# A change to a kernel

A Trainium2 kernel in raw Bass. Each change is traced through the code before it is run; then its result is given, and at the end why.

## The inputs

From the reference program:

~~~python
kernel_name = 'mk_macaron_d1_jaxref_r8_efb70e'
_drawn_inputs = setup_inputs
def setup_inputs(seed: int=0):
    np.random.seed(seed)
    _w = jnp.asarray
    def _L0_attn_setup():
        import jax, jax.numpy as jnp
        import numpy as np
        B, S, D_IN, D_OUT = (4, 256, 128, 128)
        key = jax.random.key(seed)
        k1, k2, k3, k4 = jax.random.split(key, 4)
        scale = 1.0 / np.sqrt(D_IN)
        return {'x': jax.random.normal(k1, (B, S, D_IN), dtype=jnp.float32), 'W_q': jax.random.normal(k2, (D_IN, D_OUT), dtype=jnp.float32) * scale, 'W_k': jax.random.normal(k3, (D_IN, D_OUT), dtype=jnp.float32) * scale, 'W_v': jax.random.normal(k4, (D_IN, D_OUT), dtype=jnp.float32) * scale}
    _L0_attn_in = _L0_attn_setup()
    def _L0_ffn_setup():
        import jax, jax.numpy as jnp
        import numpy as np
        BLOCK = 16
        _GRID = jnp.array([0.0, 0.5, 1.0, 1.5, 2.0, 3.0, 4.0, 6.0], dtype=jnp.float32)
        _MID = jnp.array([0.25, 0.75, 1.25, 1.75, 2.5, 3.5, 5.0], dtype=jnp.float32)
        def fp4_quant_dequant(x):
            shape = x.shape
            xb = x.reshape(shape[:-1] + (shape[-1] // BLOCK, BLOCK))
            scale = jnp.max(jnp.abs(xb), axis=-1, keepdims=True) / 6.0
            scale = jnp.maximum(scale, jnp.float32(1e-12))
            xn = xb / scale
            idx = jnp.searchsorted(_MID, jnp.abs(xn))
            q = _GRID[idx] * jnp.sign(xn) * scale
            return q.reshape(shape)
        def fp4_linear(x, w):
            xq = fp4_quant_dequant(x)
            wq = fp4_quant_dequant(w)
            return jnp.einsum('bsk,nk->bsn', xq, wq)
        key = jax.random.key(seed)
        k1, k2, k3, k4 = jax.random.split(key, 4)
        H, I = (128, 352)
        x = jax.random.normal(k1, (4, 512, H), dtype=jnp.float32)
        w_gate = jax.random.normal(k2, (I, H), dtype=jnp.float32) * 0.02
        w_up = jax.random.normal(k3, (I, H), dtype=jnp.float32) * 0.02
        w_down = jax.random.normal(k4, (H, I), dtype=jnp.float32) * 0.02
        return {'x': x, 'w_gate': w_gate, 'w_up': w_up, 'w_down': w_down}
    _L0_ffn_in = _L0_ffn_setup()
    _d = {'L0_attn_x': _L0_attn_in['x'], 'L0_attn_W_q': _L0_attn_in['W_q'], 'L0_attn_W_k': _L0_attn_in['W_k'], 'L0_attn_W_v': _L0_attn_in['W_v'], 'L0_ffn_w_gate': _L0_ffn_in['w_gate'], 'L0_ffn_w_up': _L0_ffn_in['w_up'], 'L0_ffn_w_down': _L0_ffn_in['w_down']}
    _x0 = _d['L0_attn_x']
    _d['L0_attn_x'] = jax.random.normal(jax.random.fold_in(jax.random.key(seed), 1), (8, 512, 128), dtype=_x0.dtype)
    del _x0
    return _d
def setup_inputs(seed=0):
    import zlib
    import numpy as np
    out = dict(_drawn_inputs(seed))
    spreads = {}
    factors = {'L0_ffn_w_gate': 5.753, 'L0_ffn_w_up': 5.591, 'L0_ffn_w_down': 5.614}
    for name, (base, spread) in spreads.items():
        noise = np.random.default_rng([zlib.crc32(name.encode()), seed]).standard_normal(out[name].shape)
        drawn = base * np.exp(spread * noise) if base else spread * noise
        out[name] = jnp.asarray(drawn.astype(out[name].dtype))
    for name, factor in factors.items():
        out[name] = (out[name] * factor).astype(out[name].dtype)
    return out
~~~

## The kernel

This version passes the check below.

~~~python
from contextlib import ExitStack
import concourse.bass as bass
from concourse import mybir
F32 = mybir.dt.float32
BF16 = mybir.dt.bfloat16
ALU = mybir.AluOpType
ACT = mybir.ActivationFunctionType
AX = mybir.AxisListType
P = 128
BLOCK = 16
EPS = 1e-5
LEAST_SCALE = 1e-12
ROUND_SQUARE = 0.19 * 2.0 ** 22
ROUND_BASE = 1.125 * 2.0 ** 22
TIE_DOWN = 1.0 + 2.0 ** -21
def macaron_kernel(nc, x, W_q, W_k, W_v, w_gate, w_up, w_down, out):
    B, SEQ, D = x.shape
    F = w_gate.shape[0]
    T = SEQ // P
    NB = D // BLOCK
    FB = F // BLOCK
    FC = -(-F // P)
    FLAST = F - (FC - 1) * P
    WR = 88
    WC = F // WR
    PAIRS = 2
    assert D == P and T == 4 and WR * WC == F
    x_v = x.rearrange("b (t p) d -> p (b t) d", p=P)
    out_v = out.rearrange("b (t p) d -> p (b t) d", p=P)
    with ExitStack() as ctx:
        def sb(name, shape, dt=F32):
            return ctx.enter_context(nc.sbuf_tensor(name, shape, dt))
        def bank(name):
            return ctx.enter_context(nc.psum_tensor(name, [P, 512], F32))
        def sem(name):
            return ctx.enter_context(nc.semaphore(name))
        resid = sb("resid", [P, B * T, D])
        ident = sb("ident", [P, P])
        ident_b = sb("ident_b", [P, P], BF16)
        causal = sb("causal", [P, P], BF16)
        minus_half = sb("minus_half", [P, T])
        round_base = sb("round_base", [P, 1])
        w_raw = [sb("w_gate_raw", [P, WC * D]), sb("w_up_raw", [P, WC * D]), sb("w_down_raw", [P, F])]
        w_amax = sb("w_amax", [P, 3, WC * NB])
        w_nscale = sb("w_nscale", [P, 3, WC * NB])
        w_down_scale = sb("w_down_scale", [P, 3, WC * NB])
        w_inv = sb("w_inv", [P, 3, WC * NB])
        w_v = sb("w_v", [P, 3, 512])
        w_sq = sb("w_sq", [P, 3, 512], BF16)
        w_sum = sb("w_sum", [P, 3, 512])
        w_q4 = sb("w_q4", [P, 3, 512])
        wguT = sb("wguT", [P, 2, F])
        wdT = sb("wdT", [P, FC, D])
        qkv_raw = sb("qkv_raw", [P, 3, P])
        qkT = sb("qkT", [P, 2, P])
        w_qk = sb("w_qk", [P, P])
        w_v_sb = qkv_raw[:, 2, :]
        xn = sb("xn", [P, T, D])
        x_amax = sb("x_amax", [P, T * NB])
        x_nscale = sb("x_nscale", [P, T * NB])
        x_down_scale = sb("x_down_scale", [P, T * NB])
        x_inv = sb("x_inv", [P, T * NB])
        x_v4 = sb("x_v4", [P, T * D])
        x_sq = sb("x_sq", [P, T * D], BF16)
        x_sum = sb("x_sum", [P, T * D])
        x_ngrid = sb("x_ngrid", [P, T * D])
        xq = sb("xq", [P, 2, T, D])
        x_magic = sb("x_magic", [P, T * D])
        xqT = sb("xqT", [P, 2, T * P])
        sg = sb("sg", [P, 2, 2, F])
        hid = sb("hid", [P, 2, 2, F])
        h_amax = sb("h_amax", [P, 2, 2 * FB])
        h_down_scale = sb("h_down_scale", [P, 2, 2 * FB])
        h_nscale = sb("h_nscale", [P, 2, 2 * FB])
        h_inv = sb("h_inv", [P, 2, 2 * FB])
        h_v4 = sb("h_v4", [P, 2, 2 * F])
        h_sq = sb("h_sq", [P, 2, 2 * F], BF16)
        h_sum = sb("h_sum", [P, 2, 2 * F])
        h_ngrid = sb("h_ngrid", [P, 2, 2 * F])
        hq = sb("hq", [P, 2, 2, FC * P])
        hqT = sb("hqT", [P, 2, FC * P])
        mixed = sb("mixed", [P, T, P])
        an = sb("an", [P, T, D])
        anT = sb("anT", [P, 2, T * P])
        aqT = sb("aqT", [P, 2, T * P])
        av = sb("av", [P, 2, T, D])
        nmax = sb("nmax", [P, T])
        probs = sb("probs", [P, 2, T * P])
        rowsum = sb("rowsum", [P, 2, T])
        rinv = sb("rinv", [P, 2, T])
        probsT = sb("probsT", [P, 2, T * P])
        b_x = bank("b_x")
        b_g = ctx.enter_context(nc.psum_tensor("b_g", [P, 2, 512], F32))
        b_u = ctx.enter_context(nc.psum_tensor("b_u", [P, 2, 512], F32))
        b_t = ctx.enter_context(nc.psum_tensor("b_t", [P, 2, 512], F32))
        b_d = bank("b_d")
        s_x0 = sem("x0_loaded")
        s_x1 = sem("x1_loaded")
        s_x2 = sem("x_rest_loaded")
        s_w = [sem("w_gate_loaded"), sem("w_up_loaded"), sem("w_down_loaded")]
        s_wqkv = sem("wqkv_loaded")
        s_const = sem("constants_made")
        s_wzero = sem("w_raw_zeroed")
        s_wmath = sem("w_math")
        s_wround = sem("w_round_math")
        s_wv = sem("w_v_ready")
        s_wsq = sem("w_sq_ready")
        s_wq4 = sem("w_q4_ready")
        s_wT = sem("w_transposed")
        s_wcopy = sem("w_copied")
        s_qkT = sem("qk_transposed")
        s_qkTc = sem("qk_copied")
        s_qk = sem("w_qk_done")
        s_qkc = sem("w_qk_copied")
        s_xb = sem("x_scale_math")
        s_xscale = sem("x_scale_ready")
        s_xinv = sem("x_inv_ready")
        s_xv = sem("x_v4_ready")
        s_xsq = sem("x_sq_ready")
        s_xmagic = sem("x_magic_ready")
        s_xsum = sem("x_sum_done")
        s_xgrid = sem("x_grid_ready")
        s_xq = sem("xq_ready")
        s_xT = sem("x_transposed")
        s_xqT = sem("xqT_ready")
        s_gate = sem("gate_done")
        s_up = sem("up_done")
        s_silu = sem("silu_done")
        s_h = sem("hidden_done")
        s_hmath = sem("h_scale_math")
        s_hinv = sem("h_inv_ready")
        s_hns = sem("h_nscale_ready")
        s_hv = sem("h_v4_ready")
        s_hsq = sem("h_sq_ready")
        s_hsum = sem("h_sum_done")
        s_hgrid = sem("h_grid_ready")
        s_hq = sem("hq_ready")
        s_hT = sem("h_transposed")
        s_hqT = sem("hqT_ready")
        s_down = sem("down_done")
        s_ffn = sem("ffn_done")
        s_an = sem("an_ready")
        s_anT = sem("an_transposed")
        s_anTc = sem("anT_ready")
        s_aq = sem("q_done")
        s_aqT = sem("aqT_ready")
        s_avp = sem("v_done")
        s_av = sem("av_ready")
        s_sc = sem("scores_done")
        s_nmax = sem("nmax_ready")
        s_exp = sem("probs_ready")
        s_pT = sem("probs_transposed")
        s_pTc = sem("probsT_ready")
        s_o = sem("mixed_done")
        s_rinv = sem("rinv_ready")
        s_mixed = sem("mixed_scaled")
        s_att = sem("attention_done")
        s_out = sem("stored")
        class LayerNorm:
            def __init__(self, name, rows):
                self.rows = rows
                self.stats = sb(f"{name}_stats", [P, T, 6])
                self.mean_var = sb(f"{name}_mean_var", [P, T, 2])
                self.nmean = sb(f"{name}_nmean", [P, T])
                self.var_eps = sb(f"{name}_var_eps", [P, T])
                self.rstd = sb(f"{name}_rstd", [P, T])
                self.nmean_rstd = sb(f"{name}_nmean_rstd", [P, T])
                self.s_stats = sem(f"{name}_stats_done")
                self.s_mean_var = sem(f"{name}_mean_var_done")
                self.s_var = sem(f"{name}_var_ready")
                self.s_rstd = sem(f"{name}_rstd_math")
                self.s_rows = sem(f"{name}_rows_ready")
        ffn_norm = LayerNorm("ffn_norm", xn)
        att_norm = LayerNorm("att_norm", an)
        block = ctx.enter_context(nc.Block())
        def tiles(b, n=T):
            return resid[:, bass.ds(b * T, n), :]
        NONE = -10
        def steps(step, first, last):
            for k in range(first, last + 1):
                step(k, k)
        def loop(eng, step, first, last, unroll):
            with eng.Fori(first, last + 2 - unroll, unroll) as i:
                for u in range(unroll):
                    step(i + u, first + u)
        def run_layers(eng, first, attend, last, weights):
            for k in (-2, -1, 0):
                first(k, k)
                weights(k)
            steps(first, 1, 1)
            loop(eng, first, 2, B - 3, 2)
            attend(-2, -2, (0, 1, 2))
            steps(first, B - 2, B - 2)
            attend(-2, -2, (3,))
            attend(-1, -1, (0,))
            first(B - 1, B - 1, 0, (0, 1))
            attend(-1, -1, (1,))
            first(B - 1, B - 1, 0, (2,))
            attend(-1, -1, (2,))
            first(B, B, 0, (0, 1))
            attend(-1, -1, (3,))
            first(B, B, 0, (2,))
            attend(0, 0, (0,))
            first(B + 1, B + 1, 0, (0,))
            attend(0, 0, (1,))
            first(B + 1, B + 1, 0, (1, 2))
            attend(0, 0, (2, 3))
            steps(attend, 1, 1)
            loop(eng, attend, 2, B - 3, 2)
            last(-3, -3, 1, (0,))
            attend(B - 2, B - 2, (0,))
            last(-3, -3, 1, (1,))
            attend(B - 2, B - 2, (1,))
            last(-3, -3, 1, (2,))
            attend(B - 2, B - 2, (2, 3))
            last(-2, -2, 1, (0,))
            attend(B - 1, B - 1, (0,))
            last(-2, -2, 1, (1,))
            attend(B - 1, B - 1, (1,))
            last(-2, -2, 1, (2,))
            attend(B - 1, B - 1, (2,))
            last(-1, -1, 1, (0,))
            attend(B - 1, B - 1, (3,))
            last(-1, -1, 1, (1,))
            attend(B, B, (0, 1, 2))
            last(-1, -1, 1, (2,))
            attend(B, B, (3,))
            last(0, 0, 1)
            last(1, 1, None)
            loop(eng, last, 2, B - 3, 2)
            steps(last, B - 2, B + 1)
        def seq(k):
            return 0 <= k < B
        def pair(k):
            return 0 <= k < PAIRS * B
        @block.sync
        def _(sp):
            sp.dma_start(resid[:, 0:T, :], x_v[:, 0:T, :]).then_inc(s_x0, 16)
            sp.wait_ge(s_wzero, 2)
            sp.dma_start(w_raw[0][0:WR, :].rearrange("p (c k) -> p c k", c=WC),
                         w_gate.rearrange("(c p) k -> p c k", p=WR)).then_inc(s_w[0], 16)
            sp.dma_start(w_raw[1][0:WR, :].rearrange("p (c k) -> p c k", c=WC),
                         w_up.rearrange("(c p) k -> p c k", p=WR)).then_inc(s_w[1], 16)
            sp.dma_start(resid[:, T:2 * T, :], x_v[:, T:2 * T, :]).then_inc(s_x1, 16)
            sp.dma_start(w_raw[2][:, :], w_down).then_inc(s_w[2], 16)
            sp.dma_start(resid[:, 2 * T:, :], x_v[:, 2 * T:, :]).then_inc(s_x2, 16)
            for n, w in enumerate((W_q, W_k, W_v)):
                sp.dma_start(qkv_raw[:, n, :], w).then_inc(s_wqkv, 16)
            with sp.Fori(0, B) as b:
                sp.wait_ge(s_ffn, b + B + 1)
                sp.dma_start(out_v[:, bass.ds(b * T, T), :], tiles(b)).then_inc(s_out, 16)
            sp.wait_ge(s_out, 16 * B)
        @block.gpsimd
        def _(pool):
            g = nc.gpsimd
            g.memset(w_raw[0][:, :], 0.0).then_inc(s_wzero, 1)
            g.memset(w_raw[1][:, :], 0.0).then_inc(s_wzero, 1)
            g.memset(minus_half[:, :], -0.5).then_inc(s_const, 1)
            g.memset(round_base[:, :], ROUND_BASE).then_inc(s_const, 1)
            g.memset(ident[:, :], 0.0).then_inc(s_const, 1)
            g.memset(ident_b[:, :], 0.0).then_inc(s_const, 1)
            g.memset(causal[:, :], 0.0).then_inc(s_const, 1)
            g.memset(hq[:, :, :, F:], 0.0).then_inc(s_const, 1)
            pool.wait_ge(s_const, 6)
            for m in (ident, ident_b):
                g.affine_select(out=m[:, :], in_=m[:, :], compare_op=ALU.not_equal, fill=1.0, base=0,
                                pattern=[[-1, P]], channel_multiplier=1).then_inc(s_const, 1)
            g.affine_select(out=causal[:, :], in_=causal[:, :], compare_op=ALU.is_ge, fill=-3.0e38, base=0,
                            pattern=[[-1, P]], channel_multiplier=1).then_inc(s_const, 1)
            def inv_std(norm, n, start):
                pool.wait_ge(norm.s_var, n + 1)
                if not start:
                    pool.wait_ge(norm.s_rows, n)
                g.tensor_tensor(norm.rstd[:, :], norm.var_eps[:, :], minus_half[:, :],
                                ALU.pow).then_inc(norm.s_rstd, 1)
                pool.wait_ge(norm.s_rstd, 2 * n + 1)
                g.tensor_tensor(norm.nmean_rstd[:, :], norm.nmean[:, :], norm.rstd[:, :],
                                ALU.mult).then_inc(norm.s_rstd, 1)
            def x_quotient(n):
                pool.wait_ge(s_xinv, n + 1)
                g.tensor_tensor(x_v4[:, :].rearrange("p (n k) -> p n k", k=BLOCK),
                                xn[:, :, :].rearrange("p t (n k) -> p (t n) k", k=BLOCK),
                                x_inv[:, :].unsqueeze(2).to_broadcast([P, T * NB, BLOCK]),
                                ALU.mult).then_inc(s_xv, 1)
            def x_add_magic(n):
                pool.wait_ge(s_xmagic, n + 1)
                pool.wait_ge(s_xgrid, n)
                g.tensor_tensor(x_sum[:, :], x_magic[:, :], x_v4[:, :], ALU.add).then_inc(s_xsum, 1)
            def x_rescale(n, par, start):
                pool.wait_ge(s_xgrid, n + 1)
                pool.wait_ge(s_xscale, n + 1)
                if not start:
                    pool.wait_ge(s_xT, n - 1)
                g.tensor_tensor(xq[:, par, :, :].rearrange("p t (n k) -> p (t n) k", k=BLOCK),
                                x_ngrid[:, :].rearrange("p (n k) -> p n k", k=BLOCK),
                                x_nscale[:, :].unsqueeze(2).to_broadcast([P, T * NB, BLOCK]),
                                ALU.mult).then_inc(s_xq, 1)
            def h_quotient(n, j):
                pool.wait_ge(s_hinv, n + 1)
                g.tensor_tensor(h_v4[:, j, :].rearrange("p (n k) -> p n k", k=BLOCK),
                                hid[:, j, :, :].rearrange("p t (n k) -> p (t n) k", k=BLOCK),
                                h_inv[:, j, :].unsqueeze(2).to_broadcast([P, 2 * FB, BLOCK]),
                                ALU.mult).then_inc(s_hv, 1)
            def h_rescale(n, j, start):
                pool.wait_ge(s_hgrid, n + 1)
                pool.wait_ge(s_hns, n + 1)
                if not start:
                    pool.wait_ge(s_hT, 2 * n - 2)
                for t in range(2):
                    last = g.tensor_tensor(hq[:, j, t, 0:F].rearrange("p (n k) -> p n k", k=BLOCK),
                                           h_ngrid[:, j, t * F:(t + 1) * F].rearrange("p (n k) -> p n k", k=BLOCK),
                                           h_nscale[:, j, t * FB:(t + 1) * FB].unsqueeze(2)
                                           .to_broadcast([P, FB, BLOCK]), ALU.mult)
                last.then_inc(s_hq, 1)
            def ffn(base):
                def step(b, k, lead=0, parts=(0, 1, 2)):
                    n = base + b
                    xn_, xk = n + (lead or 0), k + lead if lead is not None else NONE
                    if 0 in parts:
                        if pair(2 * k - 3):
                            h_rescale(2 * n - 3, 1, base == 0 and k == 2)
                        if seq(xk + 1):
                            x_quotient(xn_ + 1)
                        if pair(2 * k - 1):
                            h_quotient(2 * n - 1, 1)
                    if 1 in parts:
                        if seq(xk + 1):
                            x_add_magic(xn_ + 1)
                        if seq(xk + 2):
                            inv_std(ffn_norm, xn_ + 2, base == 0 and xk == -2)
                    if 2 in parts:
                        if pair(2 * k - 2):
                            h_rescale(2 * n - 2, 0, base == 0 and k == 1)
                        if seq(xk + 1):
                            x_rescale(xn_ + 1, (xk + 1) % 2, base == 0 and xk < 1)
                        if pair(2 * k):
                            h_quotient(2 * n, 0)
                return step
            def att_step(b, k, parts=range(T)):
                if seq(k + 2) and 1 in parts:
                    inv_std(att_norm, b + 2, k == -2)
                if seq(k - 1) and 3 in parts:
                    pool.wait_ge(s_mixed, b)
                    g.tensor_tensor(tiles(b - 1), tiles(b - 1), mixed[:, :, :], ALU.add).then_inc(s_att, 1)
            run_layers(pool, ffn(0), att_step, ffn(B), lambda k: None)
        @block.scalar
        def _(act):
            s = nc.scalar
            def w_square(m):
                act.wait_ge(s_wv, m + 1)
                n = F if m == 2 else WC * D
                s.activation(w_sq[:, m, 0:n], w_v[:, m, 0:n], ACT.Square, scale=ROUND_SQUARE ** 0.5).then_inc(s_wsq, 1)
            def w_copy(m):
                act.wait_ge(s_wT, m + 1)
                if m < 2:
                    s.activation(wguT[:, m, :], b_g[:, m, 0:F], ACT.Copy).then_inc(s_wcopy, 1)
                else:
                    s.activation(wdT[:, 0:FC - 1, :], b_t[:, 0, 0:(FC - 1) * P].rearrange("p (c n) -> p c n", n=P),
                                 ACT.Copy, scale=0.5).then_inc(s_wcopy, 1)
                    s.activation(wdT[0:FLAST, FC - 1, :], b_t[0:FLAST, 0, (FC - 1) * P:FC * P],
                                 ACT.Copy, scale=0.5).then_inc(s_wcopy, 1)
            def normalise(norm, n, b):
                act.wait_ge(norm.s_rstd, 2 * n + 2)
                for t in range(T):
                    last = s.activation(norm.rows[:, t, :], resid[:, bass.ds(b * T + t, 1), :], ACT.Identity,
                                        bias=norm.nmean_rstd[:, t:t + 1], scale=norm.rstd[:, t:t + 1])
                last.then_inc(norm.s_rows, 1)
            def x_scales(n):
                act.wait_ge(s_xb, 2 * n + 2)
                act.wait_ge(s_xq, n)
                s.activation(x_nscale[:, :], x_down_scale[:, :], ACT.Copy, scale=-1.0 / TIE_DOWN).then_inc(s_xscale, 1)
            def h_scales(n, j, start):
                act.wait_ge(s_hmath, 2 * n + 2)
                if not start:
                    act.wait_ge(s_hq, n - 1)
                s.activation(h_nscale[:, j, :], h_down_scale[:, j, :], ACT.Copy, scale=-1.0 / TIE_DOWN).then_inc(s_hns, 1)
            def x_square(n):
                act.wait_ge(s_xv, n + 1)
                s.activation(x_sq[:, :], x_v4[:, :], ACT.Square, scale=ROUND_SQUARE ** 0.5).then_inc(s_xsq, 1)
            def x_round_number(n):
                act.wait_ge(s_xsq, n + 1)
                act.wait_ge(s_xgrid, n)
                s.activation(x_magic[:, :], x_sq[:, :], ACT.Identity, bias=round_base[:, :]).then_inc(s_xmagic, 1)
            def x_copy(n, par, start):
                act.wait_ge(s_xT, n + 1)
                if not start:
                    act.wait_ge(s_up, 2 * n - 2)
                s.activation(xqT[:, par, :], b_x[:, :], ACT.Copy).then_inc(s_xqT, 1)
            def silu(n, j, start):
                act.wait_ge(s_gate, n + 1)
                if not start:
                    act.wait_ge(s_h, n - 1)
                s.activation(sg[:, j, :, :], b_g[:, :, 0:F], ACT.Silu).then_inc(s_silu, 1)
            def h_square(n, j):
                act.wait_ge(s_hv, n + 1)
                s.activation(h_sq[:, j, :], h_v4[:, j, :], ACT.Square, scale=ROUND_SQUARE ** 0.5).then_inc(s_hsq, 1)
            def h_copy(n, start):
                for t in range(2):
                    act.wait_ge(s_hT, 2 * n + t + 1)
                    if not start:
                        act.wait_ge(s_down, 2 * n - 1 + t)
                    s.activation(hqT[:, t, :], b_t[:, t, 0:FC * P], ACT.Copy).then_inc(s_hqT, 1)
            def ffn_finish(n, b):
                act.wait_ge(s_down, 4 * n + 4)
                s.activation(tiles(b), b_d[:, :].rearrange("p (t d) -> p t d", t=T), ACT.Copy).then_inc(s_ffn, 1)
            def ffn(base):
                def step(b, k, lead=0, parts=(0, 1, 2)):
                    g = base + b
                    gx, xk = g + (lead or 0), k + lead if lead is not None else NONE
                    start = base == 0
                    if 0 in parts:
                        if pair(2 * k - 1):
                            h_scales(2 * g - 1, 1, start and k == 1)
                        if seq(xk + 1):
                            x_scales(gx + 1)
                        if seq(k):
                            silu(2 * g, 0, start and k == 0)
                    if 1 in parts:
                        if seq(xk + 1):
                            x_square(gx + 1)
                            x_round_number(gx + 1)
                        if pair(2 * k - 3):
                            h_copy(2 * g - 3, False)
                        if pair(2 * k - 1):
                            h_square(2 * g - 1, 1)
                        if seq(k):
                            silu(2 * g + 1, 1, start and k == 0)
                    if 2 in parts:
                        if seq(xk + 2):
                            if xk >= -1:
                                act.wait_ge(s_xv, gx + 2)
                            normalise(ffn_norm, gx + 2, b + lead + 2)
                        if pair(2 * k - 3):
                            ffn_finish(g - 2, b - 2)
                        if seq(k):
                            h_scales(2 * g, 0, start and k == 0)
                        if pair(2 * k - 2):
                            h_copy(2 * g - 2, start and k == 1)
                        if seq(k + 1):
                            x_copy(g + 1, (k + 1) % 2, start and k < 1)
                        if seq(k):
                            h_square(2 * g, 0)
                return step
            def weights(k):
                if k == -2:
                    w_square(0)
                elif k == -1:
                    w_square(1)
                    w_copy(0)
                    w_copy(1)
                else:
                    w_square(2)
                    w_copy(2)
                    act.wait_ge(s_qkT, 1)
                    s.activation(qkT[:, :, :], b_d[:, 0:2 * P].rearrange("p (m n) -> p m n", n=P),
                                 ACT.Copy).then_inc(s_qkTc, 1)
                    act.wait_ge(s_qk, 1)
                    s.activation(w_qk[:, :], b_d[:, 0:P], ACT.Copy, scale=float(D) ** -0.5).then_inc(s_qkc, 1)
            def att_step(b, k, parts=range(T)):
                for i in parts:
                    n = 4 * b + i
                    if seq(k):
                        act.wait_ge(s_nmax, n + 1)
                        if k > 0 or i >= 2:
                            act.wait_ge(s_pT, n - 1)
                        if i == 0 and k >= 2:
                            act.wait_ge(s_rinv, b - 1)
                        w = (i + 1) * P
                        s.activation(probs[:, i % 2, 0:w], b_g[:, i % 2, 0:w], ACT.Exp, bias=nmax[:, i:i + 1],
                                     accum_out=rowsum[:, k % 2, i:i + 1]).then_inc(s_exp, 1)
                    if seq(k + 1):
                        nxt = (k + 1) % 2
                        if i == 0:
                            act.wait_ge(s_anT, b + 2)
                            if k >= 1:
                                act.wait_ge(s_sc, 4 * b)
                                act.wait_ge(s_avp, b)
                            s.activation(anT[:, nxt, :], b_x[:, :], ACT.Copy).then_inc(s_anTc, 1)
                        if i == 1:
                            act.wait_ge(s_aq, b + 2)
                            s.activation(aqT[:, nxt, :], b_x[:, :], ACT.Copy).then_inc(s_aqT, 1)
                        if i == 3:
                            act.wait_ge(s_avp, b + 2)
                            if k >= 1:
                                act.wait_ge(s_o, 4 * b)
                            s.activation(av[:, nxt, :, :], b_x[:, :].rearrange("p (t d) -> p t d", t=T),
                                         ACT.Copy).then_inc(s_av, 1)
                    if i == 2 and seq(k - 1):
                        par = (k - 1) % 2
                        act.wait_ge(s_o, 4 * b)
                        act.wait_ge(s_rinv, b)
                        act.wait_ge(s_att, b - 1)
                        for t in range(T):
                            last = s.activation(mixed[:, t, :], b_t[:, par, t * P:(t + 1) * P], ACT.Copy,
                                                scale=rinv[:, par, t:t + 1])
                        last.then_inc(s_mixed, 1)
            run_layers(act, ffn(0), att_step, ffn(B), weights)
        @block.vector
        def _(dve):
            v = nc.vector
            def blocks(ap):
                return ap.rearrange("p (n k) -> p n k", k=BLOCK)
            def spread(ap, n):
                return ap.unsqueeze(2).to_broadcast([P, n, BLOCK])
            def w_quantise(m):
                n = F if m == 2 else WC * D
                c = n // BLOCK
                dve.wait_ge(s_w[m], 16)
                v.tensor_reduce(w_amax[:, m, 0:c], blocks(w_raw[m][:, 0:n]), AX.X, ALU.max,
                                apply_absolute_value=True).then_inc(s_wmath, 1)
                dve.wait_ge(s_wmath, 3 * m + 1)
                v.tensor_scalar(w_down_scale[:, m, 0:c], w_amax[:, m, 0:c], TIE_DOWN / 6.0, LEAST_SCALE,
                                ALU.mult, ALU.max)
                v.tensor_scalar(w_nscale[:, m, 0:c], w_amax[:, m, 0:c], 1.0 / 6.0, LEAST_SCALE,
                                ALU.mult, ALU.max).then_inc(s_wmath, 1)
                dve.wait_ge(s_wmath, 3 * m + 2)
                v.reciprocal(w_inv[:, m, 0:c], w_down_scale[:, m, 0:c]).then_inc(s_wmath, 1)
                dve.wait_ge(s_wmath, 3 * m + 3)
                v.tensor_tensor(blocks(w_v[:, m, 0:n]), blocks(w_raw[m][:, 0:n]), spread(w_inv[:, m, 0:c], c),
                                ALU.mult).then_inc(s_wv, 1)
            def w_round(m):
                n = F if m == 2 else WC * D
                c = n // BLOCK
                dve.wait_ge(s_wsq, m + 1)
                v.scalar_tensor_tensor(w_sum[:, m, 0:n], w_sq[:, m, 0:n], ROUND_BASE, w_v[:, m, 0:n],
                                       ALU.add, ALU.add).then_inc(s_wround, 1)
                dve.wait_ge(s_wround, 2 * m + 1)
                v.scalar_tensor_tensor(w_v[:, m, 0:n], w_sq[:, m, 0:n], ROUND_BASE, w_sum[:, m, 0:n],
                                       ALU.add, ALU.subtract).then_inc(s_wround, 1)
                dve.wait_ge(s_wround, 2 * m + 2)
                v.scalar_tensor_tensor(blocks(w_q4[:, m, 0:n]), blocks(w_v[:, m, 0:n]), -1.0,
                                       spread(w_nscale[:, m, 0:c], c), ALU.mult, ALU.mult).then_inc(s_wq4, 1)
            def moments(norm, b):
                for t in range(T):
                    last = v.bn_stats(norm.stats[:, t, :], resid[:, bass.ds(b * T + t, 1), :])
                last.then_inc(norm.s_stats, 1)
            def mean_variance(norm):
                for t in range(T):
                    last = v.bn_aggr(norm.mean_var[:, t, :], norm.stats[:, t, :])
                last.then_inc(norm.s_mean_var, 1)
            def var_plus_eps(norm, n, start):
                dve.wait_ge(norm.s_mean_var, n + 1)
                if not start:
                    dve.wait_ge(norm.s_rstd, 2 * n)
                v.tensor_scalar(norm.nmean[:, :], norm.mean_var[:, :, 0], -1.0, None, ALU.mult)
                v.tensor_scalar(norm.var_eps[:, :], norm.mean_var[:, :, 1], EPS, None, ALU.add).then_inc(norm.s_var, 1)
            def x_largest(n):
                dve.wait_ge(ffn_norm.s_rows, n + 1)
                v.tensor_reduce(x_amax[:, :], xn[:, :, :].rearrange("p t (n k) -> p (t n) k", k=BLOCK), AX.X,
                                ALU.max, apply_absolute_value=True).then_inc(s_xb, 1)
            def x_down(n):
                dve.wait_ge(s_xb, 2 * n + 1)
                dve.wait_ge(s_xscale, n)
                v.tensor_scalar(x_down_scale[:, :], x_amax[:, :], TIE_DOWN / 6.0, LEAST_SCALE,
                                ALU.mult, ALU.max).then_inc(s_xb, 1)
            def x_inverse(n):
                dve.wait_ge(s_xb, 2 * n + 2)
                dve.wait_ge(s_xv, n)
                v.reciprocal(x_inv[:, :], x_down_scale[:, :]).then_inc(s_xinv, 1)
            def hidden(n, j):
                dve.wait_ge(s_silu, n + 1)
                dve.wait_ge(s_up, n + 1)
                v.tensor_tensor(hid[:, j, :, :], sg[:, j, :, :], b_u[:, :, 0:F], ALU.mult).then_inc(s_h, 1)
            def h_largest(n, j):
                dve.wait_ge(s_h, n + 1)
                v.tensor_reduce(h_amax[:, j, :], hid[:, j, :, :].rearrange("p t (n k) -> p (t n) k", k=BLOCK), AX.X,
                                ALU.max, apply_absolute_value=True).then_inc(s_hmath, 1)
            def h_down(n, j, start):
                dve.wait_ge(s_hmath, 2 * n + 1)
                if not start:
                    dve.wait_ge(s_hns, n - 1)
                v.tensor_scalar(h_down_scale[:, j, :], h_amax[:, j, :], TIE_DOWN / 6.0, LEAST_SCALE,
                                ALU.mult, ALU.max).then_inc(s_hmath, 1)
            def h_inverse(n, j, start):
                dve.wait_ge(s_hmath, 2 * n + 2)
                if not start:
                    dve.wait_ge(s_hv, n - 1)
                v.reciprocal(h_inv[:, j, :], h_down_scale[:, j, :]).then_inc(s_hinv, 1)
            def x_take_magic(n):
                dve.wait_ge(s_xsum, n + 1)
                dve.wait_ge(s_xq, n)
                v.tensor_tensor(x_ngrid[:, :], x_magic[:, :], x_sum[:, :], ALU.subtract).then_inc(s_xgrid, 1)
            def h_add_magic(n, j):
                dve.wait_ge(s_hsq, n + 1)
                v.scalar_tensor_tensor(h_sum[:, j, :], h_sq[:, j, :], ROUND_BASE, h_v4[:, j, :],
                                       ALU.add, ALU.add).then_inc(s_hsum, 1)
            def h_take_magic(n, j, start):
                dve.wait_ge(s_hsum, n + 1)
                if not start:
                    dve.wait_ge(s_hq, n - 1)
                v.scalar_tensor_tensor(h_ngrid[:, j, :], h_sq[:, j, :], ROUND_BASE, h_sum[:, j, :],
                                       ALU.add, ALU.subtract).then_inc(s_hgrid, 1)
            def ffn(base):
                def step(b, k, lead=0, parts=(0, 1, 2)):
                    g = base + b
                    gx, xk = g + (lead or 0), k + lead if lead is not None else NONE
                    x1, x2 = seq(xk + 1), seq(xk + 2)
                    start = base == 0 and k == 1
                    h1, r0, h0 = pair(2 * k - 1), pair(2 * k - 2), pair(2 * k)
                    if 0 in parts:
                        if h1:
                            hidden(2 * g - 1, 1)
                        if x1:
                            x_largest(gx + 1)
                        if h1:
                            h_largest(2 * g - 1, 1)
                        if x1:
                            x_down(gx + 1)
                        if h1:
                            h_down(2 * g - 1, 1, start)
                        if x1:
                            x_inverse(gx + 1)
                        if h1:
                            h_inverse(2 * g - 1, 1, start)
                    if 1 in parts:
                        if r0:
                            h_add_magic(2 * g - 2, 0)
                        if x2:
                            if base == 0:
                                if k == -2:
                                    dve.wait_ge(s_x0, 16)
                                elif k == -1:
                                    dve.wait_ge(s_x1, 16)
                                elif k == 0:
                                    dve.wait_ge(s_x2, 16)
                            else:
                                dve.wait_ge(s_att, b + lead + 3)
                            moments(ffn_norm, b + lead + 2)
                            dve.wait_ge(ffn_norm.s_stats, gx + 3)
                        if r0:
                            h_take_magic(2 * g - 2, 0, start)
                        if x2:
                            mean_variance(ffn_norm)
                    if 2 in parts:
                        if h0:
                            hidden(2 * g, 0)
                        if x2:
                            var_plus_eps(ffn_norm, gx + 2, base == 0 and xk == -2)
                        if h0:
                            h_largest(2 * g, 0)
                        if base == 0 and k == -1:
                            w_quantise(1)
                        if h0:
                            h_down(2 * g, 0, base == 0 and k == 0)
                        if x1:
                            x_take_magic(gx + 1)
                        if h0:
                            h_inverse(2 * g, 0, base == 0 and k == 0)
                        if h1:
                            h_add_magic(2 * g - 1, 1)
                            h_take_magic(2 * g - 1, 1, start)
                return step
            def weights(k):
                if k == -2:
                    w_quantise(0)
                elif k == -1:
                    w_round(0)
                    w_round(1)
                else:
                    w_quantise(2)
                    w_round(2)
            def normalise(norm, n, b):
                dve.wait_ge(norm.s_rstd, 2 * n + 2)
                for t in range(T):
                    last = v.tensor_scalar(norm.rows[:, t, :], resid[:, bass.ds(b * T + t, 1), :].rearrange("p o d -> p (o d)"),
                                           norm.rstd[:, t:t + 1], norm.nmean_rstd[:, t:t + 1], ALU.mult, ALU.add)
                last.then_inc(norm.s_rows, 1)
            def probs_copy(n, i, start):
                dve.wait_ge(s_pT, n + 1)
                if not start:
                    dve.wait_ge(s_o, n - 1)
                w = (i + 1) * P
                v.tensor_copy(probsT[:, i % 2, 0:w], b_u[:, i % 2, 0:w]).then_inc(s_pTc, 1)
            def att_step(b, k, parts=range(T)):
                for i in parts:
                    n = 4 * b + i
                    if seq(k):
                        dve.wait_ge(s_sc, n + 1)
                        if k > 0:
                            dve.wait_ge(s_exp, n - 3)
                        if i == 1 and seq(k + 2):
                            dve.wait_ge(att_norm.s_stats, b + 3)
                        v.tensor_reduce(nmax[:, i:i + 1], b_g[:, i % 2, 0:(i + 1) * P], AX.X, ALU.max,
                                        negate=True).then_inc(s_nmax, 1)
                    elif i == 1 and seq(k + 2):
                        dve.wait_ge(att_norm.s_stats, b + 3)
                    if i == 0 and seq(k - 1):
                        probs_copy(n - 1, 3, False)
                    elif i > 0 and seq(k):
                        probs_copy(n - 1, i - 1, k == 0 and i <= 2)
                    if i == 0 and seq(k + 2):
                        dve.wait_ge(s_ffn, b + 3)
                        moments(att_norm, b + 2)
                    if i == 1 and seq(k + 2):
                        mean_variance(att_norm)
                        var_plus_eps(att_norm, b + 2, k == -2)
                    if i == 3 and seq(k + 2):
                        if k >= -1:
                            dve.wait_ge(s_anT, b + 2)
                        normalise(att_norm, b + 2, b + 2)
                    if i == 1 and seq(k - 1):
                        par = (k - 1) % 2
                        dve.wait_ge(s_exp, 4 * b)
                        if k >= 3:
                            dve.wait_ge(s_mixed, b - 2)
                        v.reciprocal(rinv[:, par, :], rowsum[:, par, :]).then_inc(s_rinv, 1)
            run_layers(dve, ffn(0), att_step, ffn(B), weights)
        @block.tensor
        def _(pe):
            t_ = nc.tensor
            pe.wait_ge(s_const, 9)
            def w_transpose(m):
                pe.wait_ge(s_wq4, m + 1)
                if m < 2:
                    for c in range(WC):
                        last = t_.transpose(b_g[:, m, c * WR:(c + 1) * WR], w_q4[0:WR, m, c * D:(c + 1) * D],
                                            ident[0:WR, 0:WR])
                else:
                    for c in range(FC):
                        r = P if c < FC - 1 else FLAST
                        last = t_.transpose(b_t[0:r, 0, c * P:(c + 1) * P], w_q4[:, m, c * P:c * P + r], ident[:, :])
                last.then_inc(s_wT, 1)
            def weights(k):
                if k == -1:
                    w_transpose(0)
                    w_transpose(1)
                    pe.wait_ge(s_wcopy, 2)
                elif k == 0:
                    w_transpose(2)
                    pe.wait_ge(s_wqkv, 48)
                    for m in range(2):
                        last = t_.transpose(b_d[:, m * P:(m + 1) * P], qkv_raw[:, m, :], ident[:, :])
                    last.then_inc(s_qkT, 1)
                    pe.wait_ge(s_qkTc, 1)
                    t_.matmul(b_d[:, 0:P], qkT[:, 0, :], qkT[:, 1, :], start=True, stop=True).then_inc(s_qk, 1)
                    pe.wait_ge(s_wcopy, 4)
                    pe.wait_ge(s_qkc, 1)
            def x_transpose(n, par, start):
                pe.wait_ge(s_xq, n + 1)
                if not start:
                    pe.wait_ge(s_xqT, n)
                for t in range(T):
                    last = t_.transpose(b_x[:, t * P:(t + 1) * P], xq[:, par, t, :], ident[:, :])
                last.then_inc(s_xT, 1)
            def gate(n, j, g, par, start):
                if j == 0:
                    pe.wait_ge(s_xqT, g + 1)
                if not start:
                    pe.wait_ge(s_silu, n)
                for t in range(2):
                    c = 2 * j + t
                    last = t_.matmul(b_g[:, t, 0:F], xqT[:, par, c * P:(c + 1) * P], wguT[:, 0, :], start=True, stop=True)
                last.then_inc(s_gate, 1)
            def up(n, j, par, start):
                if not start:
                    pe.wait_ge(s_h, n)
                for t in range(2):
                    c = 2 * j + t
                    last = t_.matmul(b_u[:, t, 0:F], xqT[:, par, c * P:(c + 1) * P], wguT[:, 1, :], start=True, stop=True)
                last.then_inc(s_up, 1)
            def h_transpose(n, j, start):
                pe.wait_ge(s_hq, n + 1)
                for t in range(2):
                    if not start:
                        pe.wait_ge(s_hqT, 2 * n - 1 + t)
                    for c in range(FC):
                        last = t_.transpose(b_t[:, t, c * P:(c + 1) * P], hq[:, j, t, c * P:(c + 1) * P], ident[:, :])
                    last.then_inc(s_hT, 1)
            def down(n, j, g, b):
                for t in range(2):
                    if j == 0 and t == 0 and not (isinstance(g, int) and g == 0):
                        pe.wait_ge(s_ffn, g)
                    i = 2 * j + t
                    at = b_d[:, i * P:(i + 1) * P]
                    t_.matmul(at, ident[:, :], resid[:, bass.ds(b * T + i, 1), :], start=True, stop=False)
                    pe.wait_ge(s_hqT, 2 * n + t + 1)
                    for c in range(FC):
                        r = P if c < FC - 1 else FLAST
                        last = t_.matmul(at, hqT[0:r, t, c * P:(c + 1) * P], wdT[0:r, c, :],
                                         start=False, stop=(c == FC - 1))
                    last.then_inc(s_down, 1)
            def ffn(base):
                def step(b, k, lead=0, parts=(0, 1, 2)):
                    g = base + b
                    start = base == 0
                    if 0 in parts:
                        if seq(k):
                            gate(2 * g, 0, g, k % 2, start and k == 0)
                            up(2 * g, 0, k % 2, start and k == 0)
                        if pair(2 * k - 3):
                            h_transpose(2 * g - 3, 1, False)
                    if 1 in parts:
                        if seq(k):
                            gate(2 * g + 1, 1, g, k % 2, False)
                        if pair(2 * k - 3):
                            down(2 * g - 3, 1, g - 2, b - 2)
                    if 2 in parts:
                        if seq(k):
                            up(2 * g + 1, 1, k % 2, False)
                        if pair(2 * k - 2):
                            h_transpose(2 * g - 2, 0, start and k == 1)
                        if seq(k + 1):
                            x_transpose(g + 1, (k + 1) % 2, start and k == -1)
                        if pair(2 * k - 2):
                            down(2 * g - 2, 0, g - 1, b - 1)
                return step
            def scores(n, i, par, b, first):
                if i == 0:
                    pe.wait_ge(s_aqT, b + 1)
                if not first:
                    pe.wait_ge(s_exp, n - 1)
                w = (i + 1) * P
                t_.matmul(b_g[:, i % 2, 0:w], aqT[:, par, i * P:(i + 1) * P], anT[:, par, 0:w], start=True, stop=False)
                t_.matmul(b_g[:, i % 2, i * P:w], ident_b[:, :], causal[:, :], start=False,
                          stop=True).then_inc(s_sc, 1)
            def probs_transpose(n, i, first):
                pe.wait_ge(s_exp, n + 1)
                if not first:
                    pe.wait_ge(s_pTc, n - 1)
                for c in range(i + 1):
                    last = t_.transpose(b_u[:, i % 2, c * P:(c + 1) * P], probs[:, i % 2, c * P:(c + 1) * P],
                                        ident[:, :])
                last.then_inc(s_pT, 1)
            def mix(n, i, par, b, first):
                pe.wait_ge(s_pTc, n + 1)
                if i == 0:
                    pe.wait_ge(s_av, b + 1)
                    if not first:
                        pe.wait_ge(s_mixed, b - 1)
                for c in range(i + 1):
                    last = t_.matmul(b_t[:, par, i * P:(i + 1) * P], probsT[:, i % 2, c * P:(c + 1) * P],
                                     av[:, par, c, :], start=(c == 0), stop=(c == i))
                last.then_inc(s_o, 1)
            def att_step(b, k, parts=range(T)):
                nxt = (k + 1) % 2
                for i in parts:
                    n = 4 * b + i
                    if k == -1 and i == 0:
                        pe.wait_ge(s_xqT, B)
                    elif k == -1 and i == 3:
                        pe.wait_ge(s_silu, PAIRS * B)
                    elif k == 0 and i == 1:
                        pe.wait_ge(s_h, PAIRS * B)
                    elif k == 0 and i == 2:
                        pe.wait_ge(s_hqT, 4 * B)
                    if i < 3 and seq(k):
                        scores(n + 1, i + 1, k % 2, b, k == 0 and i == 0)
                    if i == 0 and seq(k - 1):
                        probs_transpose(n - 1, 3, False)
                    elif i > 0 and seq(k):
                        probs_transpose(n - 1, i - 1, k == 0 and i <= 2)
                    if i < 2 and seq(k - 1):
                        mix(n - 2, i + 2, (k - 1) % 2, b - 1, False)
                    elif i >= 2 and seq(k):
                        mix(n - 2, i - 2, k % 2, b, k < 2)
                    if seq(k + 1):
                        if i == 0:
                            pe.wait_ge(att_norm.s_rows, b + 2)
                            if k >= 0:
                                pe.wait_ge(s_av, b + 1)
                            for t in range(T):
                                last = t_.transpose(b_x[:, t * P:(t + 1) * P], an[:, t, :], ident[:, :])
                            last.then_inc(s_anT, 1)
                        if i == 1:
                            pe.wait_ge(s_anTc, b + 2)
                            t_.matmul(b_x[:, :], w_qk[:, :], anT[:, nxt, :], start=True, stop=True).then_inc(s_aq, 1)
                        if i == 2:
                            pe.wait_ge(s_aqT, b + 2)
                            for t in range(T):
                                last = t_.matmul(b_x[:, t * P:(t + 1) * P], anT[:, nxt, t * P:(t + 1) * P], w_v_sb,
                                                 start=True, stop=True)
                            last.then_inc(s_avp, 1)
                        if i == 3:
                            scores(n + 1, 0, nxt, b + 1, k == -1)
            last_ffn = ffn(B)
            def ffn_after_attention(b, k, lead=0, parts=(0, 1, 2)):
                if k == -1:
                    pe.wait_ge(s_av, B)
                elif k == 0:
                    pe.wait_ge(s_exp, 4 * B)
                    pe.wait_ge(s_pTc, 4 * B)
                elif k == 1:
                    pe.wait_ge(s_mixed, B)
                last_ffn(b, k, lead, parts)
            run_layers(pe, ffn(0), att_step, ffn_after_attention, weights)
_INS = ["L0_attn_x", "L0_attn_W_q", "L0_attn_W_k", "L0_attn_W_v", "L0_ffn_w_gate", "L0_ffn_w_up", "L0_ffn_w_down"]
def kernel(**inputs):
    import numpy as np
    import concourse.bacc as bacc
    from concourse import mybir as mb
    from concourse.bass_utils import run_bass_kernel_spmd
    nc = bacc.Bacc("TRN2", target_bir_lowering=False, num_devices=1)
    arrays, args = {}, []
    for name in _INS:
        a = np.ascontiguousarray(inputs[name])
        arrays[name] = a
        args.append(nc.dram_tensor(name, a.shape, mb.dt.from_np(a.dtype), kind="ExternalInput").ap())
    x = inputs["L0_attn_x"]
    out = nc.dram_tensor("out", tuple(x.shape), mb.dt.from_np(np.dtype("float32")), kind="ExternalOutput").ap()
    macaron_kernel(nc, *args, out)
    r = run_bass_kernel_spmd(nc, [arrays], core_ids=[0])
    return r.results[0]["out"]
~~~

## The check

Each version is built for the chip and then run in the instruction-level simulator with its race detector on. The run must end, and the outputs must be finite and agree with the reference within bounds. A version can fail by a data race, a semaphore race, a deadlock, NaN or inf, wrong values, a read of memory that it has not written, or a refusal by the build. The simulator fills memory that was never written with NaN and refuses most reads of bytes that still belong to an earlier tile. The race detector takes semaphore waits and drains, with what follows from them, as order. Queue order serves between TensorE's matmuls and transposes, except in the row-tile case below; on another engine it does not order a compute instruction's write after an earlier compute instruction's read, whatever the distance. It also counts as data races, when nothing orders them, two engines on one PSUM bank and 32-partition quadrant, reads included; two matmuls from different row tiles of one tiling mode into one bank and quadrant; and two Pool instructions in which different Q7 cores both read or both write the same 16 partitions, the cores being counted from each operand's start partition. A wait on an engine's compute instruction covers its earlier compute instructions. Most reads of SBUF or PSUM bytes last written under another tensor's name are refused, padding included.

## Change 1, to the kernel above

~~~diff
--- before.py
+++ after.py
@@ -206,26 +206,29 @@
             first(B + 1, B + 1, 0, (1, 2))
             attend(0, 0, (2, 3))
             steps(attend, 1, 1)
+            last(-3, -3, 1, (0, 1))
             loop(eng, attend, 2, B - 3, 2)
-            last(-3, -3, 1, (0,))
+            last(-3, -3, 1, (2,))
             attend(B - 2, B - 2, (0,))
-            last(-3, -3, 1, (1,))
+            last(-2, -2, 1, (0,))
             attend(B - 2, B - 2, (1,))
-            last(-3, -3, 1, (2,))
-            attend(B - 2, B - 2, (2, 3))
-            last(-2, -2, 1, (0,))
+            last(-2, -2, 1, (1,))
+            attend(B - 2, B - 2, (2,))
+            last(-2, -2, 1, (2,))
+            attend(B - 2, B - 2, (3,))
+            last(-1, -1, 1, (0,))
             attend(B - 1, B - 1, (0,))
-            last(-2, -2, 1, (1,))
+            last(-1, -1, 1, (1,))
             attend(B - 1, B - 1, (1,))
-            last(-2, -2, 1, (2,))
+            last(-1, -1, 1, (2,))
             attend(B - 1, B - 1, (2,))
-            last(-1, -1, 1, (0,))
+            last(-2, -2, 3, (0,))
             attend(B - 1, B - 1, (3,))
-            last(-1, -1, 1, (1,))
+            last(-2, -2, 3, (1,))
             attend(B, B, (0, 1, 2))
-            last(-1, -1, 1, (2,))
+            last(-2, -2, 3, (2,))
             attend(B, B, (3,))
-            last(0, 0, 1)
+            last(0, 0, None)
             last(1, 1, None)
             loop(eng, last, 2, B - 3, 2)
             steps(last, B - 2, B + 1)
@@ -631,10 +634,12 @@
                             h_take_magic(2 * g - 2, 0, start)
                         if x2:
                             mean_variance(ffn_norm)
+                        if x2 and not h0:
+                            var_plus_eps(ffn_norm, gx + 2, base == 0 and xk == -2)
                     if 2 in parts:
                         if h0:
                             hidden(2 * g, 0)
-                        if x2:
+                        if x2 and h0:
                             var_plus_eps(ffn_norm, gx + 2, base == 0 and xk == -2)
                         if h0:
                             h_largest(2 * g, 0)
~~~

### Trace

1. Hunks in order, with B=8, T=4.
   - Hunk 1a: `last(-3, -3, 1, (0, 1))` now precedes the loop over attend k=2..5. Part 2 stays after the loop. Touches ffn_norm, `resid` tile 0, `s_att`.
   - Hunk 1b: the parts of `last(-2,-2,1)` and `last(-1,-1,1)` move one to three attend parts earlier. Attend 6 parts (2, 3) are split.
   - Hunk 1c: `last(0, 0, 1)` loses its x work (lead `None`), which becomes `last(-2, -2, 3, parts)` around the end of attention. Touches the x_* buffers, `xn`, `xq`.
   - Hunk 2: `var_plus_eps` runs in part 1 when `h0` is false, otherwise in part 2.

2. Which items does each call process? base=8.
   - `last(-3,..,1)`: xk=-2, so x2 only, with gx=6 and norm index 8.
   - `last(-2,..,1)`: xk=-1, quantise 8, norm 9.
   - `last(-1,..,1)`: xk=0, quantise 9, norm 10; `seq(k + 1)` is true, so transpose and copy 8.
   - `last(-2,..,3)`: xk=1, g=6, gx=9, so quantise 10, norm 11. With k=-2, `seq(k)`, `seq(k + 1)` and every `pair(...)` are false, so no other work is repeated.
   - `last(0,0,None)`: xk=-10, no x work; transpose 9.
   - The loop at k=2, lead 0: quantise 11, norm 12.
   
   Each index 8..12 occurs once and in order. The `b + lead` expressions in scalar and vector code sit under `seq(xk+2)`, which is false for `None`.

3. Is `var_plus_eps` issued exactly once for each x2? The guards `x2 and not h0` and `x2 and h0` are complementary. Part 1 takes k=-2,-1 in the first FFN and k=-3,-2,-1,-2 in the second; part 2 takes k>=0. Its `n` and `start` arguments are unchanged. The first half of the pair needs `s_mean_var >= n+1`, posted by `mean_variance` just before it.

4. Can `last(-3,-3,1,(0,1))` block before the attend loop? Vector waits `s_att >= b+lead+3 = 1`. Pool posts the first `s_att` in attend k=1 part 3 after `s_mixed >= 1`. ScalarE posts that in attend k=1 i=2 after `s_o >= 4` and `s_rinv >= 1`. PE gives s_o=4 in k=1 i=1 and Vector gives rinv in k=1 i=1. All of it is issued before this call. Vector then waits ffn_norm `s_stats >= 9`, which is the ninth batch. `var_plus_eps(8)` waits `s_rstd >= 16`, met by the eight earlier norms.
   
   Pool's `inv_std(8)` in part 1 waits `s_var >= 9`. Had the increment remained in part 2, Pool would have sat through the attend loop waiting on it, and the loop needs Pool's `s_att`. Hunk 2 places it in part 1, since h0=pair(-6) is false. `s_rows >= 8` has been met by ffn(0).

5. Does holding norm 8 open through attend 2..5 clash with anything? The attention norm owns separate `att_norm` tensors and semaphores. No attend step writes ffn_norm's rstd or nmean_rstd. `xn` is written only in ScalarE part 2 after the loop. `resid` tile 0 was finished by `s_att`=1, and attend k>=2 adds into tiles k-1>=1, so the later `normalise(ffn_norm, 8, 0)` sees a stable tile.

6. The ffn_norm buffers may be rewritten too early on the vector queue, where a write is not ordered after an earlier read.
   - `stats`: moments(9) follows the wait `s_mean_var >= 9` in `var_plus_eps(8)`. Closed.
   - `mean_var`: mean_variance(9) must follow var_plus_eps(8)'s reads. Between them, `last(-2,..,(0,))` runs `x_largest(8)`, waiting `s_rows >= 9`. That follows `s_rstd >= 18`, which follows `s_var >= 9`. For 10 and 11 the same wait is `s_rows >= 10` and `>= 11`; for 12 it is x_largest(11) in loop k=2 with `>= 12`. In the first FFN, k=-1 part 0 waits `s_rows >= 1` before mean_variance(1).
   - `var_eps` and `nmean`: `s_rstd >= 2n` covers both Pool readers.

7. Later `s_att` waits: `last(-2,..,1,(1,))` wants 2, `last(-1,..,1,(1,))` wants 3, `last(-2,-2,3,(1,))` wants -2+3+3=4, and loop k=2 wants 5. Attend k=5 has already posted 5 by then. The moments tile is b+lead+2 = 1, 2, 3, matching.

8. PE's wrapper waits `s_av >= B` at k=-1, now before attend 7 rather than after its part 2. Is the eighth increment available? ScalarE posts av for sequence 7 in attend k=6, i=3, after `s_avp >= 8` (PE k=6 i=2) and `s_o >= 24` (PE mixes 22 and 23 in k=6 i=0,1). That step's exp 27 wants `s_nmax >= 28`, from scores 27 issued by PE at k=6 i=2. Everything PE owes is issued before `last(-1,..,(0,))`, so no cycle.

9. `b_x` is the riskiest bank: x_transpose(8) now runs after attend 7 part 1. Attend 7 has `seq(k+1)`=seq(8) false, so it makes no b_x access on PE or ScalarE. The last earlier reader is the av copy of sequence 7, covered by `s_av >= 8`. x_transpose(8) also waits `s_xq >= 9` (Pool, last(-2,1) part 2) and `s_xqT >= 8`. x_copy(8) waits `s_xT >= 9` and `s_up >= 14`. x_transpose(9) waits `s_xqT >= 9`. No collision.

10. Does xq's two-slot buffer survive three quantised items? Rescale(8) fills slot 0 and rescale(9) slot 1. Rescale(10), xk=1, fills slot 0 and waits `s_xT >= 9`, meaning item 8 has been transposed; PE does that in `last(-1,..,(2,))`, before `last(-2,..,3,(2,))`. Rescale(11) fills slot 1 in loop k=2 and waits `s_xT >= 10`, posted at `last(0)`. PE at k=0 reads par 1 and at k=1 par 0, matching items 9 and 10.

11. Single x buffers. ScalarE's normalise(11) waits `s_xv >= 11`, posted by x_quotient(10) in part 0 of the same triple; `xn` then holds item 11 until x_largest(11) at k=2. x_quotient(n) overwrites `x_v4` only after Pool's own rescale(n-1), whose `s_xgrid >= n` implies the magic add and the square have finished. `x_nscale` is protected by `s_xq >= n`, `x_down_scale` against ScalarE's read by `s_xscale >= n`, `x_inv` by `s_xv >= n`, and `x_ngrid` by `s_xq >= n`. Parts remain 0, 1, 2 for each item, so these chains hold.

12. Did attend 6 or 7 lean on FFN parts that moved? At k=7 `nmax` waits `s_exp >= n-3`, rinv waits `s_mixed >= 5`, rowsum waits `s_rinv >= 6`, and mixed waits `s_att >= 6`. At k=8 rinv waits `s_mixed >= 6`. Each names its own reader, without FFN help.

13. Does `last(0)` without x work expose h buffers? hidden(16) overwrites `hid` slot 0 after the vector queue passed `s_hsq >= 15`, which follows h_quotient(14). `h_scales(16)` waits `s_hq >= 15`, following `s_hgrid >= 15`, so `h_sq` is free. At `h_add_magic(16)`, `s_hsq >= 17` carries the same order to `h_sum`. PE still waits `s_exp >= 32` and `s_pTc >= 32` before b_g and b_u. Nothing depended on the removed x steps.

14. Weighing: item numbering, segment order on the four queues that call `run_layers`, and buffer reuse all close. No new operand form or allocation appears. The riskiest new access is x_transpose(8) into b_x amid attention, closed by `pe.wait_ge(s_av, B)` and by attend 7 leaving b_x alone. The next is Pool's early `inv_std(8)`, closed by `var_plus_eps` in part 1. The forecast is a pass.

Verdict before the run: it passes the check (chance of passing: 93 in 100).

### Result

The version passed the check.

## Why change 1 passed

A near version deadlocked:

~~~text
DeadlockException: Deadlock detected!
simulate(): machine quiescent with 9 timeline(s) still parked — deadlock:
  Core 0: PL waits for DVE, DVE waits for PL.
  The program has branches, so an instruction said to be still to come may never run.
  Core 0: PL is stuck at I-344 (EventSemaphore, just before kernel.py:277): ffn_norm_var_ready (Sem166) is 8 and must be >= 9. DVE I-2647 (TensorScalarPtr, kernel.py:549) would add 1, but comes 51 instructions after I-2533, where DVE is stuck; 5 more instructions would add to it.
[cut]
~~~

From that version to this one:

~~~diff
--- before.py
+++ after.py
@@ -635,8 +635,10 @@
                         if x2:
                             mean_variance(ffn_norm)
+                        if x2 and not h0:
+                            var_plus_eps(ffn_norm, gx + 2, base == 0 and xk == -2)
                     if 2 in parts:
                         if h0:
                             hidden(2 * g, 0)
-                        if x2:
+                        if x2 and h0:
                             var_plus_eps(ffn_norm, gx + 2, base == 0 and xk == -2)
                         if h0:
~~~

The riskiest place is `last(-3, -3, 1, (0, 1))`, now issued before the loop over attend 2 to 5. In it Pool's `inv_std(ffn_norm, 8)` executes `pool.wait_ge(norm.s_var, n + 1)`, so it needs 9, while part 2 stays behind the loop. The new `if x2 and not h0:` posts that ninth increment in part 1, because `pair(-6)` is false.

The near version keeps `if x2:` under part 2. Its message matches: Pool is stuck with `ffn_norm_var_ready` at 8, needing 9, and the Vector TensorScalarPtr that would add 1 (I-2647) comes 51 instructions after the stuck I-2533. The vector wait is not named. It is likely `dve.wait_ge(norm.s_rstd, 2 * n + 2)` in attend 2 part 3, where `att_norm` item 4 needs 10 and Pool, parked earlier in its own order, has posted 8.

The deciding rule comes from the code and the message: each engine issues in its own order, so a wait placed before a loop needs a producer that its engine reaches without needing anything the parked engine posts later; here the loop needs Pool, so the producer must come before the loop. `mean_var` reuse still holds, since `x_largest(8)` waits `s_rows >= 9` before `mean_variance` for item 9. In `b_x`, `pe.wait_ge(s_av, B)` covers the last attention reader before `x_transpose(8)`.

On a chip. No chip run of this version is shown, and a pass in the simulator leaves that open.

The trace in hindsight. The forecast was right. Step 4 decided it: it predicted the near version's deadlock from the placement of `var_plus_eps`. It named `s_att` as what the loop needs from Pool; that is true from attend 3 on, but `att_norm.s_rstd` likely blocks sooner, in attend 2.

Step 1 is false in "move one to three attend parts earlier". Recounted, five of the six parts of `last(-2, -2, 1)` and `last(-1, -1, 1)` move three attend parts earlier, and `last(-1, -1, 1, (2,))` moves five. Nothing later uses that count.

The pass agrees with the closings on `b_x` in step 9, `xq` in step 10 and the single x buffers in step 11. No step rests on left-out lines.

To carry over. When part of a software-pipeline step is hoisted ahead of a loop on all engines, check for each wait in the hoisted part that its increment is hoisted too, and not left in a part behind the loop.
